# GpSimd prologue of the graph-convolution residual-norm kernel: ordering of the padding and identity writes

A Trainium2 kernel in raw Bass, reviewed for correctness before it was run.

## The reference

~~~python
import numpy as np
import jax
import jax.numpy as jnp
def _softmax(x, axis=-1):
    return jax.nn.softmax(x, axis=axis)
def _gelu(x):
    return jax.nn.gelu(x, approximate=True)
def _silu(x):
    return jax.nn.silu(x)
def _sigmoid(x):
    return jax.nn.sigmoid(x)
def _layernorm(x, axis=-1, eps=1e-05):
    m = jnp.mean(x, axis=axis, keepdims=True)
    v = jnp.var(x, axis=axis, keepdims=True)
    return (x - m) / jnp.sqrt(v + eps)
def _scatter_add(tgt, idx, src, axis=0):
    return tgt.at[idx].add(src)
def _segment_sum(src, seg, n):
    return jax.ops.segment_sum(src, seg, n)
kernel_name = 'mk_adj_resnorm_d1_adj_r2_8c29f2'
def setup_inputs(seed: int=0):
    np.random.seed(seed)
    _w = jnp.asarray
    def _rec_inputs():
        import jax
        import jax.numpy as jnp
        _gk = jax.random.key(seed)
        x = -0.000929 + 1 * jax.random.normal(jax.random.fold_in(_gk, 1), (1354, 128), jnp.float32)
        _a = jax.random.bernoulli(jax.random.fold_in(_gk, 2), 0.00295421, (1354, 1354))
        _af = _a.astype(jnp.float32)
        adj = _af
        return (x, adj)
    x, adj = _rec_inputs()
    def _L0_gnn_setup():
        import jax, jax.numpy as jnp
        import numpy as np
        N = 4096
        F_IN = 128
        FILTERS = 128
        EDGE_PROB = 0.004
        key = jax.random.key(seed)
        k_x, k_a, k_w1, k_w2, k_w3 = jax.random.split(key, 5)
        x = jax.random.normal(k_x, (N, F_IN), dtype=jnp.float32)
        A = (jax.random.uniform(k_a, (N, N)) < EDGE_PROB).astype(jnp.float32)
        scale = 1.0 / np.sqrt(F_IN)
        W1 = jax.random.normal(k_w1, (F_IN, FILTERS), dtype=jnp.float32) * scale
        W2 = jax.random.normal(k_w2, (F_IN, FILTERS), dtype=jnp.float32) * scale
        W3 = jax.random.normal(k_w3, (F_IN, FILTERS), dtype=jnp.float32) * scale
        return {'x': x, 'A': A, 'W1': W1, 'W2': W2, 'W3': W3}
    _L0_gnn_all = _L0_gnn_setup()
    _L0_gnn_in = {k: v for k, v in _L0_gnn_all.items() if k in ('W1', 'W2', 'W3')}
    del _L0_gnn_all
    return {'x': x, 'adj': adj, 'L0_gnn_W1': _L0_gnn_in['W1'], 'L0_gnn_W2': _L0_gnn_in['W2'], 'L0_gnn_W3': _L0_gnn_in['W3']}
def reference(x, adj, L0_gnn_W1, L0_gnn_W2, L0_gnn_W3):
    import jax
    import jax.numpy as jnp
    def _L0_gnn_ref(x, A, W1, W2, W3):
        import jax, jax.numpy as jnp
        import numpy as np
        N = 4096
        F_IN = 128
        FILTERS = 128
        EDGE_PROB = 0.004
        A2 = A @ A
        A3 = A2 @ A
        f1 = A @ x @ W1
        f2 = A2 @ x @ W2
        f3 = A3 @ x @ W3
        return (f1 + f2 + f3) / 3.0
    x = _layernorm(x + _L0_gnn_ref(x, adj, L0_gnn_W1, L0_gnn_W2, L0_gnn_W3), axis=-1)
    return x
_drawn_inputs = setup_inputs
def setup_inputs(seed=0):
    import zlib
    import numpy as np
    out = dict(_drawn_inputs(seed))
    spreads = {}
    factors = {}
    for name, (base, spread) in spreads.items():
        noise = np.random.default_rng([zlib.crc32(name.encode()), seed]).standard_normal(out[name].shape)
        drawn = base * np.exp(spread * noise) if base else spread * noise
        out[name] = jnp.asarray(drawn.astype(out[name].dtype))
    for name, factor in factors.items():
        out[name] = (out[name] * factor).astype(out[name].dtype)
    return out
~~~

## The kernel before

This version failed with a data race:

~~~text
RaceCondition: Serialization hazard (Pool instruction with Q7 core 0 writing SBUF partitions 96-111 then Pool instruction with Q7 core 6 writing SBUF partitions 96-111): the earlier instruction is Pool instruction #5 and engine Pool is only synchronized with Pool instructions through #4 when the current instruction issues; two Q7 cores both reading, or both writing, the same 16 SBUF partitions at the same time can corrupt data and hang the Pool engine (seen on trn2 hardware). Make the Pool engine wait for the earlier instruction's completion before it issues the current one.
Earlier instruction:
I-206 :  PL Memset out=[dt.float32@x_sb_set+136320:[[1408, 32], [1, 256]]] mode=Const constant=0  update:S[pads_ready]++1
Current instruction:
I-207 :  PL Memset out=[dt.float32@a_nat_set+13728:[[15488, 128], [1408, 2], [1, 352]]] mode=Const constant=0  update:S[pads_ready]++1
~~~

~~~python
from contextlib import ExitStack
import concourse.bass as bass
from concourse import mybir
F32 = mybir.dt.float32
F32R = mybir.dt.float32r
BF16 = mybir.dt.bfloat16
U16 = mybir.dt.uint16
I32 = mybir.dt.int32
ALU = mybir.AluOpType
ACT = mybir.ActivationFunctionType
AX = mybir.AxisListType
P = 128
Q = 32
G = P // Q
EPS = 1e-5
LEAD = 3
def gnn_resnorm(nc: bass.Bass, x: bass.AP, adj: bass.AP, w1: bass.AP, w2: bass.AP, w3: bass.AP, out: bass.AP):
    N, F = x.shape
    T = -(-N // (G * Q))
    SPAN = T * Q
    TAIL = N - (G - 1) * SPAN
    TF = TAIL // Q
    REST = TAIL - TF * Q
    assert F == P and 0 < REST and TF < T
    with ExitStack() as ctx:
        def sb(name, shape, dt):
            return ctx.enter_context(nc.sbuf_tensor(name, shape, dt))
        def sem(name):
            return ctx.enter_context(nc.semaphore(name))
        a_nat = sb("a_nat", [P, T, G, SPAN], F32)
        at_offset = nc.sbuf_base
        a_t_words = sb("a_t_words", [P, T, T, P], F32)
        a_t = nc.alloc_sbuf_tensor_at("a_t", [P, T, T, P], F32R, offset=at_offset)
        x_sb = sb("x_sb", [P, T, F], F32)
        x_t = sb("x_t", [P, T, P], F32)
        w_sb = sb("w_sb", [P, 3, F], F32)
        base = sb("base", [P, T, 2, F], F32)
        v = [sb(f"v{p}", [P, T, 2, F], F32R) for p in range(3)]
        ident = sb("ident", [P, P], F32)
        ones = sb("ones", [P, 1], F32)
        warm = sb("warm", [P, 512], BF16)
        eps = sb("eps", [P, 1], F32)
        u_sb = sb("u_sb", [P, 4, F], F32)
        t_sb = sb("t_sb", [P, 4, F], F32)
        y_sb = sb("y_sb", [P, T, F], F32)
        stats = sb("stats", [P, T, 6], F32)
        moments = sb("moments", [P, T, 2], F32)
        std = sb("std", [P, T], F32)
        rstd = sb("rstd", [P, T], F32)
        o_sb = sb("o_sb", [P, T, F], F32)
        low_out = sb("low_out", [P, G * SPAN], BF16)
        low_sum = sb("low_sum", [P, T], F32)
        low_all = sb("low_all", [P, 1], F32)
        flag = sb("flag", [1, 1], I32)
        a_stage = a_t_words[:, 0, :, :]
        a_rows = a_t_words[:, 1, :, :].rearrange("p s m -> p (s m)")
        bank = [ctx.enter_context(nc.psum_tensor(f"bank{i}", [P, 512], F32)) for i in range(8)]
        xt_ps = bank[0:2]
        xw_ps = bank[2:4]
        mm_ps = bank[4:8]
        NB = len(mm_ps)
        warm_ready, ident_ready, pads_ready, consts_ready = map(sem, ("warm_ready", "ident_ready", "pads_ready", "consts_ready"))
        XG = [(0, 4), (4, 8), (8, T)]
        x_in = [sem(f"x_in{i}") for i in range(len(XG))]
        x_in_cnt = [0] * len(XG)
        w_in = sem("w_in")
        a_in = [sem(f"a_in{t}") for t in range(T)]
        xt_done, xt_ready, xw_done, high0, v0_ready = map(sem, ("xt_done", "xt_ready", "xw_done", "high0", "v0_ready"))
        at_ready, mm_done, part_ready, sum_ready, high_ready, low_ready = map(
            sem, ("at_ready", "mm_done", "part_ready", "sum_ready", "high_ready", "low_ready"))
        lowsum_ready, lowall_ready, flag_done, flag_ready = map(sem, ("lowsum_ready", "lowall_ready", "flag_done", "flag_ready"))
        stats_ready, mom_ready, std_ready, rstd_ready, o_ready, out_done = map(
            sem, ("stats_ready", "mom_ready", "std_ready", "rstd_ready", "o_ready", "out_done"))
        x_dmas = [[] for _ in XG]
        for i, (a, b) in enumerate(XG):
            for g in range(G):
                e = b if g < G - 1 else min(b, TF)
                if e > a:
                    x_dmas[i].append((x_sb[g * Q:(g + 1) * Q, a:e, :],
                                      x[g * SPAN + a * Q:g * SPAN + e * Q, :].rearrange("(t c) f -> c t f", c=Q)))
            if a <= TF < b:
                x_dmas[i].append((x_sb[(G - 1) * Q:(G - 1) * Q + REST, TF, :], x[N - REST:N, :]))
        def a_dmas(t):
            got = []
            for g in range(G):
                w = SPAN if g < G - 1 else TAIL
                hs = G if t < TF else G - 1
                rows = adj[0:(G - 1) * SPAN, g * SPAN:g * SPAN + w].rearrange("(h n) j -> n h j", h=G - 1)
                if hs == G:
                    for_all = bass.AP(tensor=adj.tensor, offset=adj.offset + t * Q * N + g * SPAN,
                                      ap=[[N, Q], [SPAN * N, G], [1, w]])
                    got.append((a_nat[g * Q:(g + 1) * Q, t, :, 0:w], for_all))
                else:
                    got.append((a_nat[g * Q:(g + 1) * Q, t, 0:hs, 0:w], rows[t * Q:(t + 1) * Q]))
                if t == TF:
                    got.append((a_nat[g * Q:g * Q + REST, t, G - 1, 0:w],
                                adj[N - REST:N, g * SPAN:g * SPAN + w]))
            return got
        OG = [(0, 3), (3, 6), (6, 8), (8, TF), (TF, TF + 1)] + [(t, t + 1) for t in range(TF + 1, T)]
        out_dmas = []
        for a, b in OG:
            for g in range(G):
                if g == G - 1 and a > TF:
                    continue
                if g == G - 1 and a == TF:
                    out_dmas.append((b, out[N - REST:N, :], o_sb[g * Q:g * Q + REST, a, :]))
                    continue
                out_dmas.append((b, out[g * SPAN + a * Q:g * SPAN + b * Q, :].rearrange("(t c) f -> c t f", c=Q),
                                 o_sb[g * Q:(g + 1) * Q, a:b, :]))
        g_v0, g_rows, g_at, g_mm, g_sum = map(sem, ("g_v0", "g_rows", "g_at", "g_mm", "g_sum"))
        block = ctx.enter_context(nc.Block())
        @block.sync
        def _(sp):
            for i in range(len(XG)):
                for dst, src in x_dmas[i]:
                    if dst.shape[0] == REST:
                        sp.wait_ge(pads_ready, 1)
                    sp.dma_start(dst, src).then_inc(x_in[i], 16)
            for t in range(T):
                for dst, src in a_dmas(t):
                    if dst.shape[0] == REST:
                        sp.wait_ge(pads_ready, 2)
                    sp.dma_start(dst, src).then_inc(a_in[t], 16)
            for need, dst, src in out_dmas:
                sp.wait_ge(o_ready, need)
                sp.dma_start(dst, src).then_inc(out_done, 16)
            sp.wait_ge(out_done, 16 * len(out_dmas))
            sp.wait_ge(flag_ready, 1)
            general = sp.value_load(flag[0:1, 0:1], min_val=0, max_val=1)
            with sp.If(general > 0):
                sp.wait_ge(o_ready, 2 * T)
                for _, dst, src in out_dmas:
                    sp.dma_start(dst, src).then_inc(out_done, 16)
                sp.wait_ge(out_done, 32 * len(out_dmas))
        @block.gpsimd
        def _(pool):
            nc.gpsimd.memset(x_sb[(G - 1) * Q:, TF:, :], 0.0).then_inc(pads_ready, 1)
            nc.gpsimd.memset(a_nat[:, TF:, G - 1, :], 0.0).then_inc(pads_ready, 1)
            nc.gpsimd.memset(ident[:], 0.0).then_inc(ident_ready, 1)
            pool.wait_ge(ident_ready, 1)
            nc.gpsimd.affine_select(out=ident[:], in_=ident[:], compare_op=ALU.not_equal, fill=1.0, base=0,
                                    pattern=[[-1, P]], channel_multiplier=1).then_inc(ident_ready, 1)
            nc.gpsimd.memset(a_nat[(G - 1) * Q:, 0:TF, :, TAIL:], 0.0).then_inc(pads_ready, 1)
            nc.gpsimd.memset(a_nat[(G - 1) * Q:, TF:, 0:G - 1, TAIL:], 0.0).then_inc(pads_ready, 1)
            for n in range(2 * T):
                p, t = divmod(n, T)
                pool.wait_ge(high_ready, n + 1)
                nc.gpsimd.tensor_tensor(v[p + 1][:, t, 1, :], u_sb[:, n % 4, :], v[p + 1][:, t, 0, :].bitcast(F32),
                                        ALU.subtract).then_inc(low_ready, 1)
        @block.scalar
        def _(act):
            for i, w in enumerate((w1, w2, w3)):
                act.dma_start(w_sb[:, i, :], w).then_inc(w_in, 16)
            for i, (a, b) in enumerate(XG):
                act.wait_ge(xt_done, i + 1)
                nc.scalar.activation(x_t[:, a:b, :], xt_ps[i % 2][:, 0:(b - a) * P].rearrange("p (t n) -> p t n", n=P),
                                     ACT.Copy).then_inc(xt_ready, 1)
                for k in range(a, b):
                    if False:
                        pass
                    act.wait_ge(xw_done, k + 1)
                    nc.scalar.activation(v[0][:, k, 0, :], xw_ps[k % 2][:, 2 * F:3 * F], ACT.Copy).then_inc(high0, 1)
            def check_low(t):
                act.wait_ge(a_in[t], 16 * len(a_dmas(t)))
                act.wait_ge(pads_ready, 4)
                lows = a_nat[:, t, :, :].rearrange("p h j -> p (h j)").bitcast(U16)[:, 0:2 * G * SPAN:2]
                nc.scalar.activation(low_out[:, :], lows, ACT.Copy,
                                     accum_out=low_sum[:, t:t + 1]).then_inc(lowsum_ready, 1)
            for n in range(2 * T):
                p, t = divmod(n, T)
                if p == 0:
                    check_low(t)
                act.wait_ge(sum_ready, n + 1)
                nc.scalar.activation(v[p + 1][:, t, 0, :], u_sb[:, n % 4, :], ACT.Copy).then_inc(high_ready, 1)
            act.wait_ge(consts_ready, 1)
            for t in range(T):
                act.wait_ge(mom_ready, t + 1)
                nc.scalar.activation(std[:, t:t + 1], moments[:, t, 1:2], ACT.Sqrt, bias=eps[:, :]).then_inc(std_ready, 1)
            act.wait_ge(flag_ready, 1)
            general = act.value_load(flag[0:1, 0:1], min_val=0, max_val=1)
            with act.If(general > 0):
                for t in range(T):
                    act.wait_ge(mom_ready, T + t + 1)
                    nc.scalar.activation(std[:, t:t + 1], moments[:, t, 1:2], ACT.Sqrt, bias=eps[:, :]).then_inc(std_ready, 1)
        @block.vector
        def _(dve):
            nc.vector.memset(warm[:], 0.0).then_inc(warm_ready, 1)
            nc.vector.memset(ones[:], 1.0).then_inc(consts_ready, 1)
            nc.vector.memset(eps[:], EPS).then_inc(consts_ready, 1)
            def transpose_a(t):
                dve.wait_ge(a_in[t], 16 * len(a_dmas(t)))
                dve.wait_ge(pads_ready, 4)
                nc.vector.transpose(a_t_words[:, t, :, :].rearrange("p s (h r) -> p h s r", r=Q),
                                    a_nat[:, t, :, :].rearrange("p h (s c) -> p h s c", c=Q)
                                    ).then_inc(at_ready, 1)
            early = {4: 0, 7: 1, T - 1: 2}
            for k in range(T):
                dve.wait_ge(high0, k + 1)
                nc.vector.tensor_tensor(v[0][:, k, 1, :], xw_ps[k % 2][:, 2 * F:3 * F], v[0][:, k, 0, :].bitcast(F32),
                                        ALU.subtract)
                nc.vector.tensor_copy(base[:, k, :, :], xw_ps[k % 2][:, 0:2 * F].rearrange("p (w f) -> p w f", f=F)
                                      ).then_inc(v0_ready, 1)
                if k in early:
                    transpose_a(early[k])
            def add_up(n):
                p, t = divmod(n, T)
                ps = mm_ps[n % NB]
                dve.wait_ge(mm_done, n + 1)
                if n >= 4:
                    dve.wait_ge(low_ready, n - 3)
                nc.vector.tensor_tensor(t_sb[:, n % 4, :], ps[:, F:2 * F], base[:, t, 1 - p, :], ALU.add
                                        ).then_inc(part_ready, 1)
                dve.wait_ge(part_ready, n + 1)
                nc.vector.tensor_tensor(u_sb[:, n % 4, :], ps[:, 0:F], t_sb[:, n % 4, :], ALU.add
                                        ).then_inc(sum_ready, 1)
            for t in range(T):
                if t + LEAD < T:
                    transpose_a(t + LEAD)
                add_up(t)
            dve.wait_ge(lowsum_ready, T)
            nc.vector.tensor_reduce(low_all[:], low_sum[:], AX.X, ALU.add).then_inc(lowall_ready, 1)
            dve.wait_ge(flag_done, 1)
            nc.vector.tensor_scalar(flag[:], xt_ps[1][0:1, 0:1], 1.0, None, ALU.min).then_inc(flag_ready, 1)
            for t in range(T):
                add_up(T + t)
            def normalise(n):
                t = n % T
                dve.wait_ge(std_ready, n + 1)
                nc.vector.reciprocal(rstd[:, t:t + 1], std[:, t:t + 1]).then_inc(rstd_ready, 1)
                dve.wait_ge(rstd_ready, n + 1)
                nc.vector.tensor_scalar(o_sb[:, t, :], y_sb[:, t, :], moments[:, t, 0:1], rstd[:, t:t + 1],
                                        ALU.subtract, ALU.mult).then_inc(o_ready, 1)
            for t in range(T):
                n = 2 * T + t
                ps = mm_ps[n % NB]
                dve.wait_ge(mm_done, n + 1)
                nc.vector.scalar_tensor_tensor(t_sb[:, n % 4, :], ps[:, F:2 * F], 1.0 / 3.0, x_sb[:, t, :], ALU.mult, ALU.add
                                               ).then_inc(part_ready, 1)
                dve.wait_ge(part_ready, n + 1)
                nc.vector.scalar_tensor_tensor(y_sb[:, t, :], ps[:, 0:F], 1.0 / 3.0, t_sb[:, n % 4, :], ALU.mult, ALU.add
                                               ).then_inc(sum_ready, 1)
                dve.wait_ge(sum_ready, n + 1)
                nc.vector.bn_stats(stats[:, t, :], y_sb[:, t, :]).then_inc(stats_ready, 1)
                dve.wait_ge(stats_ready, t + 1)
                nc.vector.bn_aggr(moments[:, t, :], stats[:, t, :]).then_inc(mom_ready, 1)
                if t >= 1:
                    normalise(t - 1)
            normalise(T - 1)
            general = dve.value_load(flag[0:1, 0:1], min_val=0, max_val=1)
            with dve.If(general > 0):
                nc.vector.tensor_tensor(x_t[:, :, :], v[0][:, :, 0, :].bitcast(F32), v[0][:, :, 1, :].bitcast(F32),
                                        ALU.add).then_inc(g_v0, 1)
                for p in range(3):
                    with dve.Fori(0, T) as t:
                        n = p * T + t
                        dve.wait_ge(g_mm, n)
                        nc.vector.tensor_copy(a_rows, a_nat[:, bass.ds(t, 1), :, :].rearrange("p o h j -> p (o h j)")
                                              ).then_inc(g_rows, 1)
                        dve.wait_ge(g_rows, n + 1)
                        nc.vector.transpose(a_stage.rearrange("p s (h r) -> p h s r", r=Q),
                                            a_rows.rearrange("p (h s c) -> p h s c", h=G, c=Q)).then_inc(g_at, 1)
                        dve.wait_ge(g_mm, n + 1)
                        if p < 2:
                            here = base[:, bass.ds(t, 1), 1 - p, :]
                            nc.vector.tensor_tensor(here, mm_ps[0][:, 0:F], here, ALU.add).then_inc(g_sum, 1)
                        else:
                            nc.vector.scalar_tensor_tensor(y_sb[:, bass.ds(t, 1), :].rearrange("p o f -> p (o f)"),
                                                           mm_ps[0][:, 0:F], 1.0 / 3.0,
                                                           x_sb[:, bass.ds(t, 1), :].rearrange("p o f -> p (o f)"),
                                                           ALU.mult, ALU.add).then_inc(g_sum, 1)
                dve.wait_ge(out_done, 16 * len(out_dmas))
                dve.wait_ge(g_sum, 3 * T)
                for t in range(T):
                    nc.vector.bn_stats(stats[:, t, :], y_sb[:, t, :]).then_inc(stats_ready, 1)
                    dve.wait_ge(stats_ready, T + t + 1)
                    nc.vector.bn_aggr(moments[:, t, :], stats[:, t, :]).then_inc(mom_ready, 1)
                    normalise(T + t)
        @block.tensor
        def _(pe):
            pe.wait_ge(warm_ready, 1)
            for i in range(6):
                nc.tensor.matmul(mm_ps[i % NB][:, :], warm[:, 0:P], warm[:, :], start=True, stop=True)
            pe.wait_ge(ident_ready, 2)
            for i, (a, b) in enumerate(XG):
                pe.wait_ge(x_in[i], 16 * len(x_dmas[i]))
                if a <= TF < b:
                    pe.wait_ge(pads_ready, 1)
                if i >= 2:
                    pe.wait_ge(xt_ready, i - 1)
                for k in range(a, b):
                    mm = nc.tensor.transpose(xt_ps[i % 2][:, (k - a) * P:(k - a + 1) * P], x_sb[:, k, :], ident[:])
                mm.then_inc(xt_done, 1)
                if i == 0:
                    pe.wait_ge(w_in, 48)
                pe.wait_ge(xt_ready, i + 1)
                for k in range(a, b):
                    if k >= 2:
                        pe.wait_ge(v0_ready, k - 1)
                    nc.tensor.matmul(xw_ps[k % 2][:, 0:3 * F], x_t[:, k, :], w_sb[:, :, :].rearrange("p w f -> p (w f)"),
                                     start=True, stop=True).then_inc(xw_done, 1)
            pe.wait_ge(v0_ready, T)
            for n in range(3 * T):
                p, t = divmod(n, T)
                if p == 0:
                    pe.wait_ge(at_ready, t + 1)
                if n >= NB:
                    pe.wait_ge(sum_ready, n - NB + 1)
                for s in range(T):
                    if p >= 1 and t == 0:
                        pe.wait_ge(low_ready, (p - 1) * T + s + 1)
                    mm = nc.tensor.matmul(mm_ps[n % NB][:, 0:2 * F], a_t[:, t, s, :],
                                          v[p][:, s, :, :].rearrange("p h f -> p (h f)"),
                                          start=(s == 0), stop=(s == T - 1))
                mm.then_inc(mm_done, 1)
                if n == T - 1:
                    pe.wait_ge(consts_ready, 1)
                    pe.wait_ge(lowall_ready, 1)
                    nc.tensor.matmul(xt_ps[1][0:1, 0:1], low_all[:], ones[:], start=True, stop=True).then_inc(flag_done, 1)
            pe.wait_ge(flag_ready, 1)
            general = pe.value_load(flag[0:1, 0:1], min_val=0, max_val=1)
            with pe.If(general > 0):
                pe.wait_ge(g_v0, 1)
                for p in range(3):
                    rhs = [x_t[:, :, :], base[:, :, 1, :], base[:, :, 0, :]][p]
                    if p:
                        pe.wait_ge(g_sum, p * T)
                    with pe.Fori(0, T) as t:
                        n = p * T + t
                        pe.wait_ge(g_at, n + 1)
                        pe.wait_ge(g_sum, n)
                        for s in range(T):
                            mm = nc.tensor.matmul(mm_ps[0][:, 0:F], a_stage[:, s, :], rhs[:, s, :],
                                                  start=(s == 0), stop=(s == T - 1))
                        mm.then_inc(g_mm, 1)
_INS = ["x", "adj", "L0_gnn_W1", "L0_gnn_W2", "L0_gnn_W3"]
def kernel(**inputs):
    import numpy as _np
    import concourse.bacc as _bacc
    from concourse import mybir as _mybir
    from concourse.bass_utils import run_bass_kernel_spmd as _run
    nc = _bacc.Bacc("TRN2", target_bir_lowering=False, num_devices=1)
    arrays, args = {}, []
    for name in _INS:
        a = _np.ascontiguousarray(inputs[name])
        arrays[f"in_{name}_dram"] = a
        args.append(nc.dram_tensor(f"in_{name}_dram", a.shape, _mybir.dt.from_np(a.dtype), kind="ExternalInput").ap())
    shape = inputs["x"].shape
    args.append(nc.dram_tensor("out_0_dram", shape, _mybir.dt.float32, kind="ExternalOutput").ap())
    gnn_resnorm(nc, *args)
    r = _run(nc, [arrays], core_ids=[0])
    return r.results[0]["out_0_dram"]
~~~

## The change

The kernel computes layernorm(x + (A·xW1 + A²·xW2 + A³·xW3)/3) in Horner form, with A transposed once on chip and each vector split into a high and a low float32r part. The GpSimd engine zeroes the padding of `x_sb` and `a_nat`, builds the identity, and later forms the low parts of `v[1]` and `v[2]`. The change makes GpSimd wait for each prologue instruction before issuing the next, so that two Q7 cores never write the same sixteen partitions at once when an instruction on partitions 96–127 neighbours one on all 128.

~~~diff
--- before.py
+++ after.py
@@ -134,15 +134,20 @@
                 sp.wait_ge(out_done, 32 * len(out_dmas))
         @block.gpsimd
         def _(pool):
             nc.gpsimd.memset(x_sb[(G - 1) * Q:, TF:, :], 0.0).then_inc(pads_ready, 1)
+            pool.wait_ge(pads_ready, 1)
             nc.gpsimd.memset(a_nat[:, TF:, G - 1, :], 0.0).then_inc(pads_ready, 1)
+            pool.wait_ge(pads_ready, 2)
             nc.gpsimd.memset(ident[:], 0.0).then_inc(ident_ready, 1)
             pool.wait_ge(ident_ready, 1)
             nc.gpsimd.affine_select(out=ident[:], in_=ident[:], compare_op=ALU.not_equal, fill=1.0, base=0,
                                     pattern=[[-1, P]], channel_multiplier=1).then_inc(ident_ready, 1)
+            pool.wait_ge(ident_ready, 2)
             nc.gpsimd.memset(a_nat[(G - 1) * Q:, 0:TF, :, TAIL:], 0.0).then_inc(pads_ready, 1)
+            pool.wait_ge(pads_ready, 3)
             nc.gpsimd.memset(a_nat[(G - 1) * Q:, TF:, 0:G - 1, TAIL:], 0.0).then_inc(pads_ready, 1)
+            pool.wait_ge(pads_ready, 4)
             for n in range(2 * T):
                 p, t = divmod(n, T)
                 pool.wait_ge(high_ready, n + 1)
                 nc.gpsimd.tensor_tensor(v[p + 1][:, t, 1, :], u_sb[:, n % 4, :], v[p + 1][:, t, 0, :].bitcast(F32),
~~~

## The check

The check is the build for the chip, then a run in the instruction-level simulator with its race detector on. The run must end, and the outputs must be finite and agree with the reference within bounds. The ways it can end:

A. it passes
B. a data race: two accesses to the same memory (SBUF, PSUM or DRAM) that nothing orders, a PSUM bank conflict among them
C. a semaphore race: a wait that different increments can meet, or an increment or clear that is not ordered with a wait and can change what the wait sees
D. deadlock or hang: instructions wait on each other for ever, whether the build finds the cycle, the simulator stops, or the run times out
E. NaN or inf turns up in an output or on the way
F. wrong values: finite, but they differ from the reference by more than the check allows
G. a read of memory that was never written or still holds another tile's data, or an access out of bounds
H. the build refuses the kernel: no space, an operand or instruction that the hardware rules do not allow, or a check of the builder such as low-precision accumulation
I. the chip stops the program with an error

## The review, before the run

Sizes: N=1354, T=11, SPAN=352, TAIL=298, TF=9, REST=10. SBUF use is about 202,000 bytes per partition, below the roughly 208 KiB usable. The earlier version already reached simulation, and only waits were added.

**Pool against Pool.** The reported hazard comes from a 32-partition memset at 96 running on Q7 core 0 while a full memset uses core 6 there.
- Six prologue instructions are issued: `x_sb` pad (96–127), `a_nat` row pad (all), `ident` memset (all), `affine_select` (all), and two `a_nat` column pads (96–127).
- The waits between them are `pads_ready` 1, `pads_ready` 2, `ident_ready` 1, `ident_ready` 2 and `pads_ready` 3. Then `pool.wait_ge(pads_ready, 4)` stands before the first `tensor_tensor`.
- Each wait names the increment of the instruction just issued, so none can be met early or block for ever.
- The 22 `tensor_tensor` instructions all start at partition 0 over 128 partitions. The core mapping is the same for each and none writes bytes that another reads or writes.

**Semaphores of the prologue.** Only Pool increments `pads_ready` (to 4) and `ident_ready` (to 2). SP waits for 1 or 2 before the REST DMAs, ACT and DVE wait for 4, and PE waits for `ident_ready` 2. No Pool wait depends on another engine until `high_ready`.

**Padding coverage.** The memsets cover `[:, 9:, 3, :]`, `[96:, 0:9, :, 298:]` and `[96:, 9:, 0:3, 298:]`. With the DMAs this fills every element of `a_nat`. The only DMAs overlapping a memset are the ten-row ones, and they wait. The other DMAs interleave with the column pads in disjoint bytes (0:298 against 298:).

**PSUM.**
- `xw_ps[k % 2]` is rewritten after `v0_ready` k-1, which follows both the ACT and the DVE read of tile k-2.
- `mm_ps[n % 4]` is rewritten after `sum_ready` n-3, which follows the second DVE read of n-4.
- `xt_ps[0]` is reused after `xt_ready`. The flag matmul uses `xt_ps[1]` long after ACT has read it.
- Every accumulation group starts with `start=(s == 0)` in its own bank.

**Horner passes.** `u_sb[n % 4]` is rewritten after `low_ready` n-3. Pool waited on `high_ready` before reading, so the ACT read is also over. PE waits on `low_ready` for every s at t=0. `a_t` aliases `a_t_words`, and `at_ready` t+1 orders it; transposes are issued as 0, 1, 2 early and then t+3, so the count matches the tile.

**Deadlock.** At n=10 PE waits for `lowall_ready`. That needs `mm_done` 11, `low_ready` 7 and eleven `check_low` calls, all reachable before it. DVE then waits for `flag_done`, which PE issues next. No cycle is found.

**Suspicious waits that hold.** `act.wait_ge(consts_ready, 1)` does not by itself cover `eps`, which is the second increment. The following `mom_ready` wait comes from a later DVE instruction and does cover it. DVE loads `flag` without a `flag_ready` wait, but its later waits on its own `sum_ready` and `rstd_ready` increments cover the write.

**DMA counts.** `x_in` totals 4, 4 and 5 DMAs. `a_in` totals 4 each and 8 at t=9. `w_in` is 48. There are 23 output DMAs, giving 368. All waits take full totals.

**Values.** The 0/1 adjacency has zero low half-words, so the flag is 0 and the general branch is skipped. The DVE 32×32 block transpose gives partition (g,c) and column (h,r), consistent with the node layout of `x_sb`. The high and low parts restore precision. Padded rows have variance 0 and std √1e-5, which is finite.

**Least trusted place.** `low_out` is a discard buffer that ACT rewrites in each `check_low` with no wait on the previous write. Nobody reads it and ACT's queue is strictly FIFO, but that may not be enough for the race detector. Next is the byte-exact disjointness of the strided pads and DMAs. Nothing after the second Pool memset was tested by the earlier run.

A 0.80, B 0.09, C 0.02, D 0.02, E 0.01, F 0.03, G 0.01, H 0.01, I 0.01

Forecast: A

## The result

The version read memory that it had not written, or went out of bounds.

~~~text
RuntimeError: Attempt to read data for sbuf tensor a_t_49 (id: 8) accessed memory that's potentially conflicting with
  - a_t_words (line 27, 
~~~

## The repair

A later version passed the same check. Against the failing version:

~~~diff
--- before.py
+++ after.py
@@ -27,15 +27,17 @@
             return ctx.enter_context(nc.sbuf_tensor(name, shape, dt))
         def sem(name):
             return ctx.enter_context(nc.semaphore(name))
+        NS = 2
         a_nat = sb("a_nat", [P, T, G, SPAN], F32)
-        at_offset = nc.sbuf_base
-        a_t_words = sb("a_t_words", [P, T, T, P], F32)
-        a_t = nc.alloc_sbuf_tensor_at("a_t", [P, T, T, P], F32R, offset=at_offset)
+        a_t = sb("a_t", [P, T, T, P], F32R)
+        a_turned = sb("a_turned", [P, NS, T, P], F32)
         x_sb = sb("x_sb", [P, T, F], F32)
         x_t = sb("x_t", [P, T, P], F32)
         w_sb = sb("w_sb", [P, 3, F], F32)
-        base = sb("base", [P, T, 2, F], F32)
-        v = [sb(f"v{p}", [P, T, 2, F], F32R) for p in range(3)]
+        xw = sb("xw", [P, T, 3, F], F32)
+        v_even = sb("v_even", [P, T, 2, F], F32R)
+        v_odd = sb("v_odd", [P, T, 2, F], F32R)
+        v = [v_even, v_odd, v_even]
         ident = sb("ident", [P, P], F32)
         ones = sb("ones", [P, 1], F32)
         warm = sb("warm", [P, 512], BF16)
@@ -47,13 +49,12 @@
         moments = sb("moments", [P, T, 2], F32)
         std = sb("std", [P, T], F32)
         rstd = sb("rstd", [P, T], F32)
-        o_sb = sb("o_sb", [P, T, F], F32)
         low_out = sb("low_out", [P, G * SPAN], BF16)
         low_sum = sb("low_sum", [P, T], F32)
         low_all = sb("low_all", [P, 1], F32)
         flag = sb("flag", [1, 1], I32)
-        a_stage = a_t_words[:, 0, :, :]
-        a_rows = a_t_words[:, 1, :, :].rearrange("p s m -> p (s m)")
+        a_stage = a_turned[:, 0, :, :]
+        a_rows = a_turned[:, 1, :, :].rearrange("p s m -> p (s m)")
         bank = [ctx.enter_context(nc.psum_tensor(f"bank{i}", [P, 512], F32)) for i in range(8)]
         xt_ps = bank[0:2]
         xw_ps = bank[2:4]
@@ -65,9 +66,9 @@
         x_in_cnt = [0] * len(XG)
         w_in = sem("w_in")
         a_in = [sem(f"a_in{t}") for t in range(T)]
-        xt_done, xt_ready, xw_done, high0, v0_ready = map(sem, ("xt_done", "xt_ready", "xw_done", "high0", "v0_ready"))
-        at_ready, mm_done, part_ready, sum_ready, high_ready, low_ready = map(
-            sem, ("at_ready", "mm_done", "part_ready", "sum_ready", "high_ready", "low_ready"))
+        xt_done, xt_ready, xw_done, xw_ready, high0, low0 = map(sem, ("xt_done", "xt_ready", "xw_done", "xw_ready", "high0", "low0"))
+        at_turned, at_ready, mm_done, part_ready, sum_ready, high_ready, low_ready = map(
+            sem, ("at_turned", "at_ready", "mm_done", "part_ready", "sum_ready", "high_ready", "low_ready"))
         lowsum_ready, lowall_ready, flag_done, flag_ready = map(sem, ("lowsum_ready", "lowall_ready", "flag_done", "flag_ready"))
         stats_ready, mom_ready, std_ready, rstd_ready, o_ready, out_done = map(
             sem, ("stats_ready", "mom_ready", "std_ready", "rstd_ready", "o_ready", "out_done"))
@@ -103,11 +104,16 @@
                 if g == G - 1 and a > TF:
                     continue
                 if g == G - 1 and a == TF:
-                    out_dmas.append((b, out[N - REST:N, :], o_sb[g * Q:g * Q + REST, a, :]))
+                    out_dmas.append((b, out[N - REST:N, :], y_sb[g * Q:g * Q + REST, a, :]))
                     continue
                 out_dmas.append((b, out[g * SPAN + a * Q:g * SPAN + b * Q, :].rearrange("(t c) f -> c t f", c=Q),
-                                 o_sb[g * Q:(g + 1) * Q, a:b, :]))
-        g_v0, g_rows, g_at, g_mm, g_sum = map(sem, ("g_v0", "g_rows", "g_at", "g_mm", "g_sum"))
+                                 y_sb[g * Q:(g + 1) * Q, a:b, :]))
+        g_rows, g_at, g_mm, g_sum = map(sem, ("g_rows", "g_at", "g_mm", "g_sum"))
+        early = {4: 0, 7: 1, T - 1: 2}
+        assert len(early) == LEAD
+        checks = {T + 1 + (3 * k) // 2: k for k in range(T)}
+        FLAG_AT = max(checks) + 1
+        assert len(checks) == T and FLAG_AT + 2 < 3 * T
         block = ctx.enter_context(nc.Block())
         @block.sync
         def _(sp):
@@ -147,6 +153,10 @@
             pool.wait_ge(pads_ready, 3)
             nc.gpsimd.memset(a_nat[(G - 1) * Q:, TF:, 0:G - 1, TAIL:], 0.0).then_inc(pads_ready, 1)
             pool.wait_ge(pads_ready, 4)
+            for k in range(T):
+                pool.wait_ge(high0, k + 1)
+                nc.gpsimd.tensor_tensor(v[0][:, k, 1, :], xw[:, k, 2, :], v[0][:, k, 0, :].bitcast(F32),
+                                        ALU.subtract).then_inc(low0, 1)
             for n in range(2 * T):
                 p, t = divmod(n, T)
                 pool.wait_ge(high_ready, n + 1)
@@ -156,31 +166,40 @@
         def _(act):
             for i, w in enumerate((w1, w2, w3)):
                 act.dma_start(w_sb[:, i, :], w).then_inc(w_in, 16)
+            def store_at(t):
+                act.wait_ge(at_turned, t + 1)
+                nc.scalar.activation(a_t[:, t, :, :], a_turned[:, t % NS, :, :], ACT.Copy).then_inc(at_ready, 1)
+            def check_low(t):
+                if t:
+                    act.wait_ge(lowsum_ready, t)
+                lows = a_nat[:, t, :, :].rearrange("p h j -> p (h j)").bitcast(U16)[:, 0:2 * G * SPAN:2]
+                nc.scalar.activation(low_out[:, :], lows, ACT.Copy,
+                                     accum_out=low_sum[:, t:t + 1]).then_inc(lowsum_ready, 1)
             for i, (a, b) in enumerate(XG):
                 act.wait_ge(xt_done, i + 1)
                 nc.scalar.activation(x_t[:, a:b, :], xt_ps[i % 2][:, 0:(b - a) * P].rearrange("p (t n) -> p t n", n=P),
                                      ACT.Copy).then_inc(xt_ready, 1)
                 for k in range(a, b):
-                    if False:
-                        pass
-                    act.wait_ge(xw_done, k + 1)
-                    nc.scalar.activation(v[0][:, k, 0, :], xw_ps[k % 2][:, 2 * F:3 * F], ACT.Copy).then_inc(high0, 1)
-            def check_low(t):
-                act.wait_ge(a_in[t], 16 * len(a_dmas(t)))
-                act.wait_ge(pads_ready, 4)
-                lows = a_nat[:, t, :, :].rearrange("p h j -> p (h j)").bitcast(U16)[:, 0:2 * G * SPAN:2]
-                nc.scalar.activation(low_out[:, :], lows, ACT.Copy,
-                                     accum_out=low_sum[:, t:t + 1]).then_inc(lowsum_ready, 1)
+                    act.wait_ge(xw_ready, k + 1)
+                    nc.scalar.activation(v[0][:, k, 0, :], xw[:, k, 2, :], ACT.Copy).then_inc(high0, 1)
+                    if k in early:
+                        store_at(early[k])
             for n in range(2 * T):
                 p, t = divmod(n, T)
-                if p == 0:
-                    check_low(t)
+                if p == 0 and t + LEAD < T:
+                    store_at(t + LEAD)
                 act.wait_ge(sum_ready, n + 1)
+                if p == 1:
+                    act.wait_ge(mm_done, T)
                 nc.scalar.activation(v[p + 1][:, t, 0, :], u_sb[:, n % 4, :], ACT.Copy).then_inc(high_ready, 1)
+                if n in checks:
+                    check_low(checks[n])
             act.wait_ge(consts_ready, 1)
             for t in range(T):
                 act.wait_ge(mom_ready, t + 1)
                 nc.scalar.activation(std[:, t:t + 1], moments[:, t, 1:2], ACT.Sqrt, bias=eps[:, :]).then_inc(std_ready, 1)
+                if 2 * T + t in checks:
+                    check_low(checks[2 * T + t])
             act.wait_ge(flag_ready, 1)
             general = act.value_load(flag[0:1, 0:1], min_val=0, max_val=1)
             with act.If(general > 0):
@@ -195,16 +214,14 @@
             def transpose_a(t):
                 dve.wait_ge(a_in[t], 16 * len(a_dmas(t)))
                 dve.wait_ge(pads_ready, 4)
-                nc.vector.transpose(a_t_words[:, t, :, :].rearrange("p s (h r) -> p h s r", r=Q),
-                                    a_nat[:, t, :, :].rearrange("p h (s c) -> p h s c", c=Q)
-                                    ).then_inc(at_ready, 1)
-            early = {4: 0, 7: 1, T - 1: 2}
+                if t >= NS:
+                    dve.wait_ge(at_ready, t - NS + 1)
+                nc.vector.transpose(a_turned[:, t % NS, :, :].rearrange("p s (h r) -> p h s r", r=Q),
+                                    a_nat[:, t, :, :].rearrange("p h (s c) -> p h s c", c=Q)).then_inc(at_turned, 1)
             for k in range(T):
-                dve.wait_ge(high0, k + 1)
-                nc.vector.tensor_tensor(v[0][:, k, 1, :], xw_ps[k % 2][:, 2 * F:3 * F], v[0][:, k, 0, :].bitcast(F32),
-                                        ALU.subtract)
-                nc.vector.tensor_copy(base[:, k, :, :], xw_ps[k % 2][:, 0:2 * F].rearrange("p (w f) -> p w f", f=F)
-                                      ).then_inc(v0_ready, 1)
+                dve.wait_ge(xw_done, k + 1)
+                nc.vector.tensor_copy(xw[:, k, :, :], xw_ps[k % 2][:, 0:3 * F].rearrange("p (w f) -> p w f", f=F)
+                                      ).then_inc(xw_ready, 1)
                 if k in early:
                     transpose_a(early[k])
             def add_up(n):
@@ -213,7 +230,7 @@
                 dve.wait_ge(mm_done, n + 1)
                 if n >= 4:
                     dve.wait_ge(low_ready, n - 3)
-                nc.vector.tensor_tensor(t_sb[:, n % 4, :], ps[:, F:2 * F], base[:, t, 1 - p, :], ALU.add
+                nc.vector.tensor_tensor(t_sb[:, n % 4, :], ps[:, F:2 * F], xw[:, t, 1 - p, :], ALU.add
                                         ).then_inc(part_ready, 1)
                 dve.wait_ge(part_ready, n + 1)
                 nc.vector.tensor_tensor(u_sb[:, n % 4, :], ps[:, 0:F], t_sb[:, n % 4, :], ALU.add
@@ -222,10 +239,6 @@
                 if t + LEAD < T:
                     transpose_a(t + LEAD)
                 add_up(t)
-            dve.wait_ge(lowsum_ready, T)
-            nc.vector.tensor_reduce(low_all[:], low_sum[:], AX.X, ALU.add).then_inc(lowall_ready, 1)
-            dve.wait_ge(flag_done, 1)
-            nc.vector.tensor_scalar(flag[:], xt_ps[1][0:1, 0:1], 1.0, None, ALU.min).then_inc(flag_ready, 1)
             for t in range(T):
                 add_up(T + t)
             def normalise(n):
@@ -233,7 +246,7 @@
                 dve.wait_ge(std_ready, n + 1)
                 nc.vector.reciprocal(rstd[:, t:t + 1], std[:, t:t + 1]).then_inc(rstd_ready, 1)
                 dve.wait_ge(rstd_ready, n + 1)
-                nc.vector.tensor_scalar(o_sb[:, t, :], y_sb[:, t, :], moments[:, t, 0:1], rstd[:, t:t + 1],
+                nc.vector.tensor_scalar(y_sb[:, t, :], y_sb[:, t, :], moments[:, t, 0:1], rstd[:, t:t + 1],
                                         ALU.subtract, ALU.mult).then_inc(o_ready, 1)
             for t in range(T):
                 n = 2 * T + t
@@ -250,11 +263,15 @@
                 nc.vector.bn_aggr(moments[:, t, :], stats[:, t, :]).then_inc(mom_ready, 1)
                 if t >= 1:
                     normalise(t - 1)
+                if n == FLAG_AT:
+                    dve.wait_ge(lowsum_ready, T)
+                    nc.vector.tensor_reduce(low_all[:], low_sum[:], AX.X, ALU.add).then_inc(lowall_ready, 1)
+                    dve.wait_ge(flag_done, 1)
+                    nc.vector.tensor_scalar(flag[:], xt_ps[1][0:1, 0:1], 1.0, None, ALU.min).then_inc(flag_ready, 1)
             normalise(T - 1)
             general = dve.value_load(flag[0:1, 0:1], min_val=0, max_val=1)
             with dve.If(general > 0):
-                nc.vector.tensor_tensor(x_t[:, :, :], v[0][:, :, 0, :].bitcast(F32), v[0][:, :, 1, :].bitcast(F32),
-                                        ALU.add).then_inc(g_v0, 1)
+                dve.wait_ge(out_done, 16 * len(out_dmas))
                 for p in range(3):
                     with dve.Fori(0, T) as t:
                         n = p * T + t
@@ -266,14 +283,13 @@
                                             a_rows.rearrange("p (h s c) -> p h s c", h=G, c=Q)).then_inc(g_at, 1)
                         dve.wait_ge(g_mm, n + 1)
                         if p < 2:
-                            here = base[:, bass.ds(t, 1), 1 - p, :]
+                            here = xw[:, bass.ds(t, 1), 1 - p, :]
                             nc.vector.tensor_tensor(here, mm_ps[0][:, 0:F], here, ALU.add).then_inc(g_sum, 1)
                         else:
                             nc.vector.scalar_tensor_tensor(y_sb[:, bass.ds(t, 1), :].rearrange("p o f -> p (o f)"),
                                                            mm_ps[0][:, 0:F], 1.0 / 3.0,
                                                            x_sb[:, bass.ds(t, 1), :].rearrange("p o f -> p (o f)"),
                                                            ALU.mult, ALU.add).then_inc(g_sum, 1)
-                dve.wait_ge(out_done, 16 * len(out_dmas))
                 dve.wait_ge(g_sum, 3 * T)
                 for t in range(T):
                     nc.vector.bn_stats(stats[:, t, :], y_sb[:, t, :]).then_inc(stats_ready, 1)
@@ -300,10 +316,10 @@
                 pe.wait_ge(xt_ready, i + 1)
                 for k in range(a, b):
                     if k >= 2:
-                        pe.wait_ge(v0_ready, k - 1)
+                        pe.wait_ge(xw_ready, k - 1)
                     nc.tensor.matmul(xw_ps[k % 2][:, 0:3 * F], x_t[:, k, :], w_sb[:, :, :].rearrange("p w f -> p (w f)"),
                                      start=True, stop=True).then_inc(xw_done, 1)
-            pe.wait_ge(v0_ready, T)
+            pe.wait_ge(low0, T)
             for n in range(3 * T):
                 p, t = divmod(n, T)
                 if p == 0:
@@ -317,16 +333,15 @@
                                           v[p][:, s, :, :].rearrange("p h f -> p (h f)"),
                                           start=(s == 0), stop=(s == T - 1))
                 mm.then_inc(mm_done, 1)
-                if n == T - 1:
+                if n == FLAG_AT + 2:
                     pe.wait_ge(consts_ready, 1)
                     pe.wait_ge(lowall_ready, 1)
                     nc.tensor.matmul(xt_ps[1][0:1, 0:1], low_all[:], ones[:], start=True, stop=True).then_inc(flag_done, 1)
             pe.wait_ge(flag_ready, 1)
             general = pe.value_load(flag[0:1, 0:1], min_val=0, max_val=1)
             with pe.If(general > 0):
-                pe.wait_ge(g_v0, 1)
                 for p in range(3):
-                    rhs = [x_t[:, :, :], base[:, :, 1, :], base[:, :, 0, :]][p]
+                    rhs = xw[:, :, 2 - p, :]
                     if p:
                         pe.wait_ge(g_sum, p * T)
                     with pe.Fori(0, T) as t:
~~~

## Which parts matter

Each of these was run through the same check:

- the repair without its part at lines 159 to 184 (from `for i, (a, b) in enumerate(XG):`) of the failing version: failed with a data race ("PsumBankConflict: PSUM bank conflict (core 0): Activation READ(bank2) and the earlier DVE READ(bank2) both use PSUM bank 2, partitions 0-31, and nothing orders them: the earlier instruction is DVE instruction #4 and engine Activation is only synchronized with DVE instructions through #1. Two engines may not access one 2048-byte PSUM bank within the same 32-partition quadrant at the same time, reads included and whether or not their bytes overlap (here partitions 0-127 on DVE and 0-127 on Activation): the bank is one single-ported RAM per partition and th")

## Why

**The fault.** Three lines give one piece of SBUF two names:

`at_offset = nc.sbuf_base`
`a_t_words = sb("a_t_words", [P, T, T, P], F32)`
`a_t = nc.alloc_sbuf_tensor_at("a_t", [P, T, T, P], F32R, offset=at_offset)`

Both tensors have the same shape and a 4-byte dtype. They therefore cover the same 11·11·128·4 = 61,952 bytes of each partition.

All writes use the first name. `transpose_a` writes `a_t_words[:, t, :, :]`, and the general branch's `a_stage` and `a_rows` are views of it. The only reader of the second name is the PE matmul with `a_t[:, t, s, :]`. No instruction ever writes `a_t`.

**The message.** It refuses a read "for sbuf tensor a_t_49" and names `a_t_words (line 27, `. Line 27 is the `return` of the helper `sb`, where `a_t_words` is allocated. The refused read must come from the PE loop over `n`, since nothing else reads `a_t`. Its loop trip is not printed.

The semaphores were in order: DVE increments `at_ready`, and PE waits for `t + 1`. The objection concerns whose bytes these are, not when they are read.

**The change.** The added Pool waits did not cause this. The same three lines stood in the version before, which stopped at the Pool hazard. With that hazard gone, the run reached the refused read.

**What removes it.**
- `a_t = sb("a_t", [P, T, T, P], F32R)` gives `a_t` storage of its own.
- `a_turned` has two F32 slots, and DVE now transposes into them.
- `store_at` copies a slot into `a_t` on ScalarE, so the tensor PE reads has a writer under its own name.
- `at_turned` orders the transpose before the copy, and `at_ready` now comes from the copy. `dve.wait_ge(at_ready, t - NS + 1)` protects the reuse of a slot.

This removes the overlap instead of hiding it from the check. No run shows that the old bytes held wrong values.

**What pays for it.** Unpadded, the failing version's tensors come to about 201,972 bytes per partition. The Trainium skill's page on SBUF puts the usable space at about 208 KiB, or 212,992 bytes. Adding the 11,264 bytes of `a_turned` alone gives 213,236, which is too much.

Sharing `v_even` between passes 0 and 2 frees 11,264 bytes, and `act.wait_ge(mm_done, T)` guards that reuse. Dropping `o_sb` frees 5,632, which is what `xw` takes beyond `base`.

**What has nothing to do with it.** The move of the flag test to `FLAG_AT`, the spreading of `check_low`, and the new `rhs` of the general branch do not touch the overlap.

**The part that was run.** Without the ScalarE part at lines 159 to 184, the repair failed with a conflict on bank 2, which is `xw_ps[0]`. There DVE already copies `xw_ps` after `xw_done`, while ScalarE still reads the same bank after the same wait. DVE instruction #4 counts out as the copy for `k = 0`, after three memsets. In the failing version `dve.wait_ge(high0, k + 1)` ordered the two reads; the repair's DVE half drops that wait, so it fails without the ScalarE half. That version also lacks the `store_at` calls, but it stopped first on the bank, so it says nothing about the overlap.

**Not settled.** The message is cut off. It does not show whether any overlapping tensor is refused or only one that was written under another name. Whether a single F32R tensor written through `.bitcast(F32)` would pass was not run.

## On a chip

Probably only the checker objects. By the Trainium skill's page on SBUF an operand is a start address with steps and counts, so both names reach the same bytes, and in the code `at_ready` orders the DVE write before the PE read. No chip run is shown, and nothing shown says how the array treats F32 bits that were never converted to float32r.

## The review in hindsight

The step that went wrong is "`a_t` aliases `a_t_words`, and `at_ready` t+1 orders it". The review saw the overlap and closed it on ordering alone. It assumed that a read through the second name is accepted once the write under the first name is finished.

Listing accesses by tensor name would have pointed at this place before any run. `a_t` has one kind of reader, the PE matmul, and no writer, while every write goes to `a_t_words`, a separate live allocation over the same 61,952 bytes. The code alone does not say that the tool refuses this, but it does show a tensor that is read and never written.

The review also wrote that "Nothing after the second Pool memset was tested by the earlier run". That meant the alias had no passing run behind it. Even so, G got 0.01, and the least trusted place was given to `low_out`, which no run above faults.

The trace of the Pool waits and the space figure of about 202,000 bytes agree with what followed.

## What to carry to other kernels

For each tensor name, list its writers and its readers; a name that is read but written only through another allocation at the same offset can be refused by the simulator even when semaphores order the two. When a change clears the first failure of a kernel, everything behind that point is still untested, so review the old lines as closely as the new ones. When an edit changes which engine reads a PSUM bank, or drops a wait between two engines' reads of it, check that the accesses left on that bank are still ordered, reads against reads included.
